# A change to a kernel

A Trainium2 kernel in raw Bass. Each change is traced through the code before it is run; then its result is given, and at the end why.

## The inputs

From the reference program:

~~~python
kernel_name = 'mk_flamingo_gated_d2_seqx_r4_d0dbe0'
~~~

The reference program's inputs, by name, type and shape:

~~~text
x: float32 [4, 512, 512]
ctx_512: float32 [4, 512, 128]
g_xattn: float32 [2]
g_ffn: float32 [2]
L0_ffn_w_gate: float32 [512, 8]
L0_ffn_w_gate_up: float32 [8, 512, 512]
L0_ffn_w_down: float32 [8, 256, 512]
L0_ffn_w_sh_gate_up: float32 [512, 2048]
L0_ffn_w_sh_down: float32 [1024, 512]
L1_ffn_gate_w: float32 [512, 32]
L1_ffn_wg: float32 [32, 512, 192]
L1_ffn_wu: float32 [32, 512, 192]
L1_ffn_wd: float32 [32, 192, 512]
L1_ffn_sg: float32 [512, 384]
L1_ffn_su: float32 [512, 384]
L1_ffn_sd: float32 [384, 512]
~~~

## The kernel

This version passes the check below. Parts that the changes do not touch are left out, as marked.

~~~python
from contextlib import ExitStack
import concourse.bass as bass
from concourse import mybir
ALU = mybir.AluOpType
ACT = mybir.ActivationFunctionType
AX = mybir.AxisListType
F32 = mybir.dt.float32
F32R = mybir.dt.float32r
I32 = mybir.dt.int32
P = 128
B, S, H = 4, 512, 512
TOK = B * S
TT = TOK // P
TPB = S // P
QH, KVH = 32, 8
D = H // QH
# ... lines 17 to 21 left out
LAG_MAX, LAG_NEG, LAG_EXP, LAG_OUT = 1, 2, 3, 4
TURN_NEG_AT, TURN_OUT_AT, TURN_AT, PV_AT = 1, 3, (6, 7, 10, 12), 2
COPY_OUT_AT, COPY_NEG_AT, COPY_TURN_AT, SCALE_AT = 1, 2, (4, 5, 6, 7), 4
def make_attention(nc, layer, t):
    x = t["x"]
    with ExitStack() as ctx:
        def sb(name, shape, dt=F32):
            return ctx.enter_context(nc.sbuf_tensor(f"{name}_{layer}", shape, dt))
        def sem(name):
            return t["sem"]("attn_" + name)
# ... lines 32 to 53 left out
        ctx_loaded, gate_loaded = sem("ctx_loaded"), sem("gate_loaded")
        x_loaded = [sem(f"x_loaded_{b}") for b in range(B)]
        ln_stats, ln_var, ln_rstd, ln_done = sem("ln_stats"), sem("ln_var"), sem("ln_rstd"), sem("ln_done")
        gate_ready, ctx_sorted, pool_set, filled = sem("gate_ready"), sem("ctx_sorted"), sem("pool_set"), sem("filled")
        q_hi, k_hi, stacked = sem("q_hi"), sem("k_hi"), sem("stacked")
        turned, turn_copied = sem("turned"), sem("turn_copied")
        max_scored, max_taken = sem("max_scored"), sem("max_taken")
        neg_hi, neg_split, neg_turned, neg_copied = sem("neg_hi"), sem("neg_split"), sem("neg_turned"), sem("neg_copied")
        neg_placed = [sem("neg_placed_even"), sem("neg_placed_odd")]
        scored, exped, v_ready, pv_done = sem("scored"), sem("exped"), sem("v_ready"), sem("pv_done")
        out_copied, out_turned = sem("out_copied"), sem("out_turned")
        recip_raw, recip_ready, out_read, x_added = sem("recip_raw"), sem("recip_ready"), sem("out_read"), sem("x_added")
# ... lines 66 to 79 left out
        def _(sp):
# ... lines 81 to 90 left out
            def step(it, k):
                u = stage(it, k, LAG_NEG)
                if u is None:
                    return
                par, slot = (k - LAG_NEG) % 2, (k - LAG_NEG) % RING
                sp.wait_ge(neg_copied, u + 1)
                for part in range(2):
                    dst = 48 + part
                    sp.dma_start(q_turned[dst:P:64, slot, :, :].bitcast(F32),
                                 neg_rows[part * G:(part + 1) * G, par, :].bitcast(F32)).then_inc(neg_placed[par], 16)
            steps(sp, step)
        @block.gpsimd
        def _(pool):
# ... lines 104 to 113 left out
            def stack(it, k):
# ... lines 115 to 123 left out
                pool.tensor_copy(q[:, :, 0:3:2, :], qx[:, :, None, :].to_broadcast([P, TPB * G, 2, D])).then_inc(q_hi, 1)
                pool.tensor_copy(kk[:, :, 4:6, :], kx[:, :, None, :].to_broadcast([P, TPB, 2, D])).then_inc(k_hi, 1)
# ... lines 126 to 155 left out
            def step(it, k):
                if isinstance(it, int) and it == 0 and k < B - 1:
                    root(k + 1)
                elif isinstance(it, int) and it == 0:
                    pool.wait_ge(ln_done, TT)
                put_v(it, k)
                stack(it, k + 1)
                add_x(it, k)
                if isinstance(it, int) and it == UNITS and k >= 1:
                    root(k - 1, B)
            steps(pool, step)
        @block.tensor
        def _(pe):
# ... lines 169 to 213 left out
            def score_for_max(it, k, c, h):
# ... lines 215 to 220 left out
                first = isinstance(it, int) and it + k - LAG_MAX == 0
# ... lines 222 to 225 left out
            def score_for_exp(it, k, c, pair):
# ... lines 227 to 232 left out
                first = isinstance(it, int) and it + k - lag == 0
# ... lines 234 to 240 left out
            def probs_times_v(it, k, c):
# ... lines 242 to 244 left out
                first = isinstance(it, int) and it + k - LAG_EXP == 0
# ... lines 246 to 254 left out
            def step(it, k):
                for slot in range(TPB * G):
                    c, h = slot // G, slot % G
                    if h == PV_AT:
                        probs_times_v(it, k, c)
                    score_for_max(it, k, c, h)
                    if slot == TURN_NEG_AT:
                        turn_neg(it, k)
                    if slot == TURN_OUT_AT:
                        turn_out(it, k)
                    for n in range(4):
                        if slot == TURN_AT[n]:
                            turn_q_or_k(it, k, n)
                    if h % 2 == 0:
                        score_for_exp(it, k, c + 1, h // 2)
            steps(pe, step)
        @block.scalar
        def _(act):
# ... lines 273 to 275 left out
            for b in range(B):
                ins = act.activation(ctx_unit[:, b * KVH:(b + 1) * KVH, :, :].rearrange("p g c d -> p c g d"),
                                     ctx_tok[:, b * TPB:(b + 1) * TPB, :].rearrange("p c (g d) -> p c g d", g=KVH),
                                     ACT.Copy)
            ins.then_inc(ctx_sorted, 1)
            def copy_neg(it, k):
                if (u := stage(it, k, LAG_NEG)) is None:
                    return
                act.wait_ge(neg_turned, u + 1)
                if not isinstance(it, int) or it + k - LAG_NEG >= 2:
                    par = (k - LAG_NEG) % 2
                    act.wait_ge(neg_placed[par], 16 * u + (0 if par == 0 else -16))
                act.activation(neg_rows[:, (k - LAG_NEG) % 2, :], turn_ps[0:2 * G, :], ACT.Copy).then_inc(neg_copied, 1)
            def copy_turned(it, k, n):
                if stage(it, k, 0) is None:
                    return
                act.wait_ge(turned, 4 * it + 4 * k + n + 1)
                if n == 0 and (not isinstance(it, int) or it + k >= RING):
                    act.wait_ge(pv_done, 4 * it + 4 * (k - RING + 1))
                dst = (q_turned if n < 2 else k_turned)[:, k, n % 2, :]
                act.activation(dst, turn_ps[:], ACT.Copy).then_inc(turn_copied, 1)
            def exp(it, k, c, pair):
                if (u := stage(it, k, LAG_EXP)) is None:
                    return
                first = isinstance(it, int) and it + k - LAG_EXP == 0
                act.wait_ge(scored, 2 * TPB * u + 2 * c + pair + 1)
                if not (first and c < 2):
                    act.wait_ge(pv_done, TPB * u + (c - 1))
                act.activation(probs[:, c % 2, pair, :, :], score_ps[:, pair, :, :], ACT.Exp,
                               scale=float(D) ** -0.5).then_inc(exped, 1)
            def copy_out(it, k):
                if (u := stage(it, k, LAG_OUT)) is None:
                    return
                act.wait_ge(pv_done, TPB * u + TPB)
                if not (isinstance(it, int) and it + k - LAG_OUT == 0):
                    act.wait_ge(out_turned, u + 0)
                act.activation(out_rows[:], out_ps[:], ACT.Copy).then_inc(out_copied, 1)
            def step(it, k):
                for n in range(2 * TPB):
                    exp(it, k, n // 2, n % 2)
                    if n == COPY_OUT_AT:
                        copy_out(it, k)
                    if n == COPY_NEG_AT:
                        copy_neg(it, k)
                    for turn in range(4):
                        if n == COPY_TURN_AT[turn]:
                            copy_turned(it, k, turn)
            steps(act, step)
        @block.vector
        def _(dve):
# ... lines 326 to 331 left out
            def moments(b, n=0):
# ... lines 333 to 340 left out
                dve.tensor_scalar(var, var, EPS, None, ALU.add).then_inc(ln_var, 1)
# ... lines 342 to 352 left out
            def take_max(it, k, c, heads):
                if (u := stage(it, k, LAG_MAX)) is None:
# ... lines 355 to 361 left out
            def split_neg(it, k):
                if (u := stage(it, k, LAG_MAX)) is None:
# ... lines 364 to 366 left out
                if not isinstance(it, int) or it + k - LAG_MAX >= 2:
# ... lines 368 to 373 left out
            def scale_out(it, k):
                if (u := stage(it, k, LAG_OUT)) is None:
# ... lines 376 to 378 left out
                if not (isinstance(it, int) and it + k - LAG_OUT == 0):
# ... lines 380 to 384 left out
                if not (isinstance(it, int) and it + k - LAG_OUT == 0):
                    dve.wait_ge(x_added, u + 0)
                dve.tensor_tensor(scaled[:], turned_out[:, :, 0:D],
                                  recip[:, :, None].to_broadcast([P, TPB * G, D]), ALU.mult).then_inc(out_read, 1)
            def step(it, k):
                if isinstance(it, int) and it == 0 and k < B - 1:
                    layernorm(k + 1)
                if isinstance(it, int) and it == UNITS and k >= 1:
                    dve.wait_ge(x_added, KVH * k)
                    moments(k - 1, B)
                for n in range(TPB * G):
                    take_max(it, k, n // G, (n % G,))
                    if n == SCALE_AT:
                        scale_out(it, k)
                split_neg(it, k)
            steps(dve, step)
# ... lines 401 to 407 stand in the diff
    HC = H // P
    FC = FS // P
    FK = 2
    FW = F // FK
# ... lines 412 to 417 left out
    with ExitStack() as ctx:
        def sb(name, shape, dt=F32):
            return ctx.enter_context(nc.sbuf_tensor(f"{name}_f{layer}", shape, dt))
        def sem(name):
            return t["sem"]("ffn_" + name)
        def soft_sem(name):
            return t["soft_sems"][layer][name]
        def dram(name, shape, dt=F32):
            return nc.dram_tensor(f"{name}_f{layer}", shape, dt, kind="Internal").ap()
# ... lines 427 to 433 stand in the diff
        x_parts = sb("x_parts", [P, 2, HC, S], F32R)
        w_router = sb("w_router", [P, HC, E])
        logits_T = sb("logits_T", [E, S])
        logits = sb("logits", [P, TT, E])
# ... lines 438 to 440 left out
            tile_hot = first_use.enter_context(nc.sbuf_tensor(f"tile_hot_f{layer}", [P, HOTS, 3, P], F32R))
        w_gu = sb("w_gu", [P, 2, HC, 2 * F])
        w_dn = sb("w_dn", [FW, 2, FK, H])
        zero_tile = sb("zero_tile", [P, H])
# ... lines 445 to 451 stand in the diff
        stat1, stat2 = sb("stat1", [P, TT]), sb("stat2", [P, TT])
        expert_base = sb("expert_base", [P, E])
        token_i, tile_i, count_i = sb("token_i", [P, TT], I32), sb("tile_i", [P, 1], I32), sb("count_i", [P, P], I32)
        token_f, tile_f, spare_f, count_f = sb("token_f", [P, TT]), sb("tile_f", [P, 1]), sb("spare_f", [P, 1]), sb("count_f", [P, P])
        code_i, part_i = sb("code_i", [P, TT, K], I32), sb("part_i", [P, TT, K], I32)
        slot_of, tile_of = sb("slot_of", [P, TT, K]), sb("tile_of", [P, TT, K])
        entry = sb("entry", [P, TT, K, 3], F32R)
        entry_w = sb("entry_w", [P, TT])
        tri, ones_m = sb("tri", [P, P]), sb("ones_m", [P, P])
# ... lines 461 to 470 stand in the diff
                return first_use.enter_context(nc.sbuf_tensor(f"{name}_f{layer}", shape, F32))
            w_sh_gate, w_sh_up = sb_first("w_sh_gate", [P, HC, FS]), sb_first("w_sh_up", [P, HC, FS])
            w_sh_down = sb_first("w_sh_down", [P, FC, H])
# ... lines 474 to 480 left out
        ln_stats, ln_var, ln_rstd, ln_done = sem("ln_stats"), sem("ln_var"), sem("ln_rstd"), sem("ln_done")
        weights_in, spare_stored, const_set = (sem(n) for n in ("weights_in", "spare_stored", "const_set"))
        router_in = sem("router_in")
        xh_stored = [sem("xh_stored_even"), sem("xh_stored_odd")]
        xt_turned, xt_copied, lT_done, lT_copied, l_turned, logits_in = (sem(n) for n in
            ("xt_turned", "xt_copied", "lT_done", "lT_copied", "l_turned", "logits_in"))
        shifted, activated, chain = sem("shifted"), sem("activated"), sem("chain")
        mask_ready, ranked, ranks_read, y0_added = sem("mask_ready"), sem("ranked"), sem("ranks_read"), sem("y0_added")
        sched_ready, sched_out, sched_in = sem("sched_ready"), sem("sched_out"), sem("sched_in")
        places_ready, slot_hot_made, tile_hot_made, hot_used = (sem(n) for n in
            ("places_ready", "slot_hot_made", "tile_hot_made", "hot_used"))
        table_ready = sem("table_ready")
        gu_done, silu_done, h_done, y_done, y_read = (sem(n) for n in ("gu_done", "silu_done", "h_done", "y_done", "y_read"))
        acc_set, expert_w = sem("acc_set"), sem("expert_w")
        in_cols, gathered, xg_turned, xg_copied = sem("in_cols"), [soft_sem("gathered_a"), soft_sem("gathered_b")], sem("xg_turned"), sem("xg_copied")
        egu_done, esilu_done, eh_done, eh_turned, eh_copied, ey_done, ey_copied = (sem(n) for n in
            ("egu_done", "esilu_done", "eh_done", "eh_turned", "eh_copied", "ey_done", "ey_copied"))
        gu_hi_done, gu_split, dn_hi_done, dn_split, xg_hi, eh_hi = (sem(n) for n in
# ... lines 499 to 508 stand in the diff
            sp.dma_start(w_router[:], t["w_router"].rearrange("(c p) e -> p c e", p=P)).then_inc(router_in, 16)
            sp.wait_ge(const_set, ZEROED)
            sp.dma_start(xh_rows[TOK:ROWS, :], zero_tile[:]).then_inc(spare_stored, 16)
            sp.dma_start(acc_rows[TOK:ROWS, :], zero_tile[:]).then_inc(acc_set, 16)
# ... lines 513 to 525 left out
            sp.wait_ge(sched_ready, 1)
            sp.dma_start(sched_dram, sched_i[:]).then_inc(sched_out, 16)
            sp.wait_ge(sched_out, 16)
            sp.dma_start(sched[0:1, 0:P, :].rearrange("a i c -> a (i c)"),
                         sched_dram.rearrange("(a i) c -> a (i c)", a=1)).then_inc(sched_in, 16)
            sp.wait_ge(y0_added, TPB)
            sp.dma_start(acc_rows[0:S, :].rearrange("(n p) d -> p n d", p=P), x[:, 0:TPB, :]).then_inc(acc_set, 16)
            for b in range(1, B):
                sp.wait_ge(y_read, TPB * b + TPB)
                sp.dma_start(acc_rows[b * S:(b + 1) * S, :].rearrange("(n p) d -> p n d", p=P),
# ... lines 536 to 539 left out
            with sp.Fori(1, E // 2) as pair:
                for half in range(2):
                    e = pair * 2 + half
                    sp.wait_ge(expert_w, 48 * e)
                    sp.nop(nofuse=True)
                    sp.wait_ge(gu_split, 2 * e - 2)
                    sp.nop(nofuse=True)
                    sp.wait_ge(dn_split, e - 1)
# ... lines 548 to 554 stand in the diff
                sp.wait_ge(result_out, 16)
        @block.gpsimd
        def _(pool):
            pool.wait_ge(ln_var, 1)
            pool.tensor_tensor(out=rstd[:, TT - TPB:TT], in0=mean_var[:, TT - TPB:TT, 1], in1=minus_half[:, TT - TPB:TT],
                               op=ALU.pow).then_inc(ln_rstd, 1)
            pool.memset(zero_tile[:], 0.0).then_inc(const_set, 1)
            pool.iota(tile_i[:], pattern=[[0, 1]], base=0, channel_multiplier=1).then_inc(const_set, 1)
            pool.iota(token_i[:], pattern=[[P, TT]], base=1, channel_multiplier=1).then_inc(const_set, 1)
            pool.iota(count_i[:], pattern=[[1, P]], base=0, channel_multiplier=0).then_inc(const_set, 1)
            pool.memset(tri[:], 1.0).then_inc(const_set, 1)
            pool.memset(ones_m[:], 1.0).then_inc(const_set, 1)
            pool.memset(ones_e[:], 1.0).then_inc(const_set, 1)
            pool.memset(reset_e[:], 1.0).then_inc(const_set, 1)
            pool.memset(reset_t[:], 1.0).then_inc(const_set, 1)
# ... lines 570 to 576 stand in the diff
            pool.affine_select(out=tri[:], in_=tri[:], compare_op=ALU.is_gt, fill=0.0, base=0,
# ... lines 578 to 584 stand in the diff
            pool.wait_ge(const_set, CONSTS)
            for f in range(FC):
                pool.wait_ge(silu_done, f + 1)
                pool.tensor_tensor(out=h_T[:, f, :], in0=silu_T[:, f % NBK, :], in1=h_T[:, f, :], op=ALU.mult
# ... lines 589 to 595 left out
            def add_y0(c):
                pool.wait_ge(y_read, c + 1)
                pool.tensor_tensor(out=x[:, c, :], in0=x[:, c, :], in1=y0(c), op=ALU.add).then_inc(y0_added, 1)
# ... lines 599 to 602 left out
                add_y0(c)
            for n in range(HOTS, PAIRS):
                slot_one_hot(n)
            pool.wait_ge(table_ready, 1)
# ... lines 607 to 652 stand in the diff
            def turn_batch(b):
                for c in range(TPB):
                    pe.wait_ge(ln_done, TPB * b + c + 1)
                    if not isinstance(b, int) or TPB * b + c >= 2:
                        pe.wait_ge(xt_copied, TPB * b + (c - 1))
                    for d in range(HC):
                        mm = pe.transpose(bank[:, c % 2, d * P:(d + 1) * P],
                                          xh[:, b % 2, c, d * P:(d + 1) * P], ident[:])
                    mm.then_inc(xt_turned, 1)
            def logits_batch(b):
                pe.wait_ge(router_in, 16)
                pe.wait_ge(xt_copied, TPB * b + TPB)
                if not isinstance(b, int) or b >= 1:
                    pe.wait_ge(lT_copied, b + 0)
                for d in range(HC):
                    mm = pe.matmul(bank[0:E, 2, :], w_router[:, d, :], xT[:, d, bass.ds(b * S, S)],
                                   start=(d == 0), stop=(d == HC - 1))
                mm.then_inc(lT_done, 1)
            def turn_logits(b):
                pe.wait_ge(lT_copied, b + 1)
                if not isinstance(b, int) or b >= 1:
                    pe.wait_ge(logits_in, b + 0)
                pe.nop(nofuse=True)
                for c in range(TPB):
                    mm = pe.transpose(bank[:, 3, c * E:(c + 1) * E], logits_T[:, c * P:(c + 1) * P], ident[0:E, 0:E])
# ... lines 678 to 690 left out
            def rank():
                pe.wait_ge(mask_ready, 1)
                pe.wait_ge(const_set, CONSTS)
                for o, m in ((6, tri), (7, ones_m)):
                    mm = pe.matmul(bank[:, o, 0:TT * E], m[:], mask[:].rearrange("p t e -> p (t e)"), start=True, stop=True)
                mm.then_inc(ranked, 1)
            def table_sum(n):
                pe.wait_ge(slot_hot_made, n + 1)
                pe.wait_ge(tile_hot_made, n + 1)
                mm = pe.matmul(bank[:, TABLE_BANK, 0:3 * P], slot_hot[:, n % HOTS, :],
# ... lines 701 to 703 left out
            def shared_gu(g, f):
# ... lines 705 to 707 left out
                for w, o in ((w_sh_gate, 0), (w_sh_up, 1)):
# ... lines 709 to 711 left out
                    for d in range(HC):
                        if g == 0:
                            mm = pe.matmul(bank[:, 2 * (n % NBK) + o, :], w[:, d, f * P:(f + 1) * P],
                                           xT[:, d, 0:S], start=(d == 0), stop=(d == HC - 1))
                            continue
                        for j, (w_part, x_part) in enumerate(PRODUCTS):
                            mm = pe.matmul(bank[:, 2 * (n % NBK) + o, :], w_sh_parts[:, o, w_part, d, :],
# ... lines 719 to 723 left out
                            elif d == HC - 1 and j == 2:
# ... lines 725 to 729 left out
            def shared_group(g):
# ... lines 731 to 737 left out
                for c in range(TPB):
                    if g > 0 or c >= 2:
                        pe.wait_ge(y_read, TPB * g + (c - 1))
                    for f in range(FC):
                        mm = pe.matmul(bank[:, 6 + c % 2, :], h_T[:, f, c * P:(c + 1) * P], w_sh_down[:, f, :],
# ... lines 743 to 747 left out
            def turn_x(i, half):
                if isinstance(i, int):
                    pe.wait_ge(gathered[half], 16 * (i // 2 + 1))
                else:
                    pe.wait_ge(gathered[half], 8 * i + (16 if half == 0 else 8))
                if not isinstance(i, int) or i >= 1:
                    pe.wait_ge(xg_copied, i + 0)
                for d in range(HC):
                    mm = pe.transpose(bank[:, 6, d * P:(d + 1) * P], xg[:, half, d * P:(d + 1) * P], ident[:])
                mm.then_inc(xg_turned, 1)
            def gate_up(i, half, e):
                pe.wait_ge(gu_split, 2 * e + 2)
                pe.wait_ge(xg_copied, i + 1)
                if not isinstance(i, int) or i >= 2:
                    pe.wait_ge(eh_done, i + (-1))
                n, par = 0, pe.snap(e % 2)
                for d in range(HC):
                    for x_part, w_part in PRODUCTS:
                        mm = pe.matmul(bank[:, half, 0:2 * F], xg_T[:, half, x_part, d, :],
                                       w_gu_parts[:, bass.ds(par, 1), w_part, d, :].rearrange("p a f -> p (a f)"),
# ... lines 768 to 770 left out
            def turn_h(i, half):
                pe.wait_ge(eh_done, i + 1)
                if not isinstance(i, int) or i >= 1:
# ... lines 774 to 777 left out
            def down(i, half, e, before=None):
                pe.wait_ge(eh_copied, i + 1)
                if before is not None:
                    pe.wait_ge(ey_copied, before)
                elif not isinstance(i, int) or i >= 2:
                    pe.wait_ge(ey_copied, i + (-1))
# ... lines 784 to 796 left out
            def step(i, half):
                e_down, e_next = expert_of(i - 2), expert_of(i + 1)
                turn_h(i - 1, 1 - half)
                turn_x(i + 2, half)
                down(i - 2, half, e_down)
                gate_up(i + 1, 1 - half, e_next)
            pe.wait_ge(sched_in, 16)
            turns = pe.value_load(turns_i[0:1, 0:1], min_val=4, max_val=64)
# ... lines 805 to 812 left out
            step(2, 0)
            turn_pairs = pe.value_load(turns_i[0:1, 3:4], min_val=1, max_val=31)
            with pe.Fori(0, turn_pairs) as pair:
                for i in range(3, 7):
                    step(pair * 4 + i, i % 2)
            left_over = pe.value_load(turns_i[0:1, 4:5], min_val=0, max_val=1)
            left_from = pe.value_load(turns_i[0:1, 5:6], min_val=4, max_val=124)
            with pe.If(left_over != 0):
                step(left_from + 3, 1)
                step(left_from + 4, 0)
            turn_h(turns * 2, 0)
            down(turns * 2 - 1, 1, expert_of(turns * 2 - 1), last_tiles(2))
            down(turns * 2, 0, expert_of(turns * 2), last_tiles(1))
        @block.scalar
        def _(act):
            def copy_batch(b):
                for c in range(TPB):
                    act.wait_ge(xt_turned, TPB * b + c + 1)
                    act.activation(xT[:, :, bass.ds(b * S + c * P, P)], bank[:, c % 2, :].rearrange("p (d m) -> p d m", d=HC),
                                   ACT.Copy).then_inc(xt_copied, 1)
            def copy_logits_T(b):
# ... lines 834 to 836 left out
                act.activation(logits_T[:], bank[0:E, 2, :], ACT.Copy).then_inc(lT_copied, 1)
            def copy_logits(b):
                act.wait_ge(l_turned, b + 1)
                act.activation(logits[:, b * TPB:(b + 1) * TPB, :].rearrange("p t e -> p (t e)"),
                               bank[:, 3, 0:TPB * E], ACT.Copy).then_inc(logits_in, 1)
# ... lines 842 to 851 left out
            if layer == 0:
                act.wait_ge(shifted, 1)
                act.activation(prob[:], above[:], ACT.Exp).then_inc(activated, 1)
# ... lines 855 to 857 left out
            def shared_x_hi(g):
                act.wait_ge(gu_done, g * FC)
                act.activation(x_parts[:, 0, :, :], xT[:, :, g * S:(g + 1) * S], ACT.Copy).then_inc(sx_hi, 1)
            def shared_w_hi(n):
                f = n % FC
                for o, w in ((0, w_sh_gate), (1, w_sh_up)):
                    act.wait_ge(gate_done if o == 0 else gu_done, n)
                    act.activation(w_sh_parts[:, o, 0, :, :], w[:, :, f * P:(f + 1) * P], ACT.Copy).then_inc(sw_hi, 1)
            def shared_silu(g, f):
# ... lines 867 to 870 left out
                if g == 0:
                    act.activation(h_T[:, f, :], bank[:, 2 * (n % NBK) + 1, :], ACT.Copy)
                act.activation(silu_T[:, n % NBK, :], bank[:, 2 * (n % NBK), :], ACT.Silu).then_inc(silu_done, 1)
# ... lines 874 to 879 left out
            for c in range(TPB):
                act.wait_ge(y_done, c + 1)
                act.activation(y0(c), bank[:, 6 + c % 2, :], ACT.Copy, scale=gate[:, 0:1]).then_inc(y_read, 1)
# ... lines 883 to 890 left out
            def split_of(i):
                return act.value_load(sched[0:1, bass.ds(i, 1), 1:2].rearrange("a i c -> a (i c)"), min_val=0, max_val=E - 1)
            def gu_hi(e, piece):
                act.wait_ge(expert_w, 48 * e + 48)
                par = e % 2 if isinstance(e, int) else act.snap(e % 2)
                rows = slice(piece * HC // 2, (piece + 1) * HC // 2)
                act.activation(w_gu_parts[:, bass.ds(par, 1), 0, rows, :].rearrange("p a d f -> p (a d f)"),
                               w_gu[:, bass.ds(par, 1), rows, :].rearrange("p a d f -> p (a d f)"), ACT.Copy
                               ).then_inc(gu_hi_done, 1)
            def dn_hi(e):
                par = e % 2 if isinstance(e, int) else act.snap(e % 2)
                act.activation(w_dn_parts[:, bass.ds(par, 1), 0, :, :].rearrange("p a f h -> p (a f h)"),
                               w_dn[:, bass.ds(par, 1), :, :].rearrange("p a f h -> p (a f h)"), ACT.Copy).then_inc(dn_hi_done, 1)
            def x_hi(i, half):
                act.wait_ge(xg_turned, i + 1)
                if not isinstance(i, int) or i >= 2:
                    act.wait_ge(egu_done, i + (-1))
                act.activation(xg_T[:, half, 0, :, :].rearrange("p d m -> p (d m)"), bank[:, 6, :], ACT.Copy).then_inc(xg_hi, 1)
            def h_hi(i, half, before=None):
                act.wait_ge(eh_turned, i + 1)
                if before is not None:
                    act.wait_ge(ey_done, before)
                elif not isinstance(i, int) or i >= 2:
                    act.wait_ge(ey_done, i + (-1))
                act.activation(hg_T[:, half, 0, :, :].rearrange("p f m -> p (f m)"), bank[0:FW, 7, 0:FK * P], ACT.Copy
                               ).then_inc(eh_hi, 1)
            def silu(i, half):
                act.wait_ge(egu_done, i + 1)
# ... lines 919 to 933 stand in the diff
                    gu_hi(late, 1)
                silu(i, half)
                h_hi(i - 1, 1 - half)
                x_hi(i + 2, half)
                e = split_of(i)
                with act.If(e != 0):
                    gu_hi(e, 0)
                y_out(i - 2, half)
                with act.If(late != 0):
                    dn_hi(late)
# ... lines 944 to 948 left out
            turns = act.value_load(turns_i[0:1, 0:1], min_val=4, max_val=64)
# ... lines 950 to 962 left out
            step(2, 0)
            with act.Fori(1, turns) as turn:
                step(turn * 2 + 1, 1)
# ... lines 966 to 973 stand in the diff
            for i in last:
                dve.bn_stats(stats[:, i, :], x[:, i, :]).then_inc(ln_stats, 1)
            dve.wait_ge(ln_stats, TPB)
            for i in last:
                dve.bn_aggr(mean_var[:, i, :], stats[:, i, :]).then_inc(ln_stats, 1)
            dve.wait_ge(ln_stats, 2 * TPB)
            dve.tensor_scalar(mean_var[:, TT - TPB:TT, 1], mean_var[:, TT - TPB:TT, 1], EPS, None, ALU.add).then_inc(ln_var, 1)
# ... lines 981 to 988 left out
            count = [0]
            def then(ins, signal=None, value=None):
                if signal is not None:
                    ins.then_inc(signal, 1)
                    dve.wait_ge(signal, value)
                    return
                count[0] += 1
                ins.then_inc(chain, 1)
                dve.wait_ge(chain, count[0])
            def over_e(a):
                return a[:, :, None].to_broadcast([P, TT, E])
            dve.wait_ge(const_set, CONSTS)
            if layer == 0:
                dve.wait_ge(logits_in, B)
                then(dve.tensor_reduce(stat1[:], logits[:], AX.X, ALU.max))
                dve.tensor_tensor(above[:], logits[:], over_e(stat1), ALU.subtract).then_inc(shifted, 1)
                dve.wait_ge(activated, 1)
                then(dve.tensor_reduce(stat1[:], prob[:], AX.X, ALU.add))
# ... lines 1007 to 1013 left out
            kth = top[:, :, K - 1:K].to_broadcast([P, TT, E])
            then(dve.tensor_tensor(above[:], prob[:], kth, ALU.is_gt))
            then(dve.tensor_tensor(tied[:], prob[:], kth, ALU.is_equal))
            then(dve.tensor_reduce(stat1[:], above[:], AX.X, ALU.add))
            then(dve.tensor_scalar(stat1[:], stat1[:], -1.0, float(K), ALU.mult, ALU.add))
            flat = "p t e -> p (t e)"
            then(dve.tensor_tensor_scan(tmp[:].rearrange(flat), reset_e[:].rearrange(flat), tied[:].rearrange(flat), 0.0,
                                        ALU.mult, ALU.add))
            then(dve.tensor_tensor(tmp[:], tmp[:], over_e(stat1), ALU.is_le))
            then(dve.tensor_tensor(tied[:], tied[:], tmp[:], ALU.mult))
            dve.tensor_tensor(mask[:], above[:], tied[:], ALU.add).then_inc(mask_ready, 1)
            then(dve.tensor_reduce(stat1[:], top[:, :, 0:K], AX.X, ALU.add))
            if layer == 1:
                then(dve.tensor_scalar(stat1[:], stat1[:], 1e-20, None, ALU.add))
            then(dve.reciprocal(stat2[:], stat1[:]))
            then(dve.tensor_scalar(stat2[:], stat2[:], gate[:, 0:1], None, ALU.mult))
            then(dve.tensor_tensor(weight[:], prob[:], over_e(stat2), ALU.mult))
            dve.wait_ge(ranked, 1)
            then(dve.tensor_copy(total_t[:], bank[:, 7, 0:TT * E].rearrange("p (t e) -> p e t", t=TT)), ranks_read, 1)
            flat_t = "p e t -> p (e t)"
# ... lines 1034 to 1040 stand in the diff
            then(dve.tensor_scalar(tiles_f[:], cnt_i[:], 1.0, None, ALU.max))
# ... lines 1042 to 1048 stand in the diff
            then(ins)
            then(dve.tensor_scalar(code_i[:], top_rows[:, :, 0:K], -1.0, None, ALU.add))
            then(dve.tensor_scalar(part_i[:], code_i[:], P - 1, None, ALU.bitwise_and))
            dve.tensor_copy(slot_of[:], part_i[:]).then_inc(places_ready, 1)
            then(dve.tensor_scalar(code_i[:], code_i[:], P.bit_length() - 1, None, ALU.logical_shift_right))
            then(dve.tensor_copy(tile_of[:], code_i[:]))
            then(dve.tensor_copy(entry[:, :, :, 0], token_f[:, :, None].to_broadcast([P, TT, K])))
            for k in range(K):
                then(dve.tensor_tensor(tmp[:], row1[:], top_rows[:, :, k:k + 1].to_broadcast([P, TT, E]), ALU.is_equal))
                then(dve.tensor_tensor(tmp[:], tmp[:], weight[:], ALU.mult))
                then(dve.tensor_reduce(entry_w[:], tmp[:], AX.X, ALU.add))
# ... lines 1060 to 1062 left out
            then(dve.tensor_scalar(before[:], ends_f[:], tile_f[:, 0:1], None, ALU.is_le))
            then(dve.tensor_tensor(before_n[:], before[:], tiles_f[:], ALU.mult))
            then(dve.tensor_reduce(ncol[:, 0:1], before[:], AX.X, ALU.add))
            then(dve.tensor_reduce(ncol[:, 1:2], before_n[:], AX.X, ALU.add))
            then(dve.tensor_scalar(next_e[:], ncol[:, 0:1], 1.0, None, ALU.add))
            then(dve.tensor_scalar(has_next[:], next_e[:], float(E), None, ALU.is_lt))
            then(dve.tensor_tensor(next_e[:], next_e[:], has_next[:], ALU.mult))
            then(dve.tensor_tensor(has_next[:], ncol[:, 1:2], tile_f[:], ALU.is_equal))
            then(dve.tensor_tensor(sched_f[:, 1:2], next_e[:], has_next[:], ALU.mult))
            then(dve.tensor_scalar(sched_f[:, 0:1], ncol[:, 0:1], float(E - 1), None, ALU.min))
            then(dve.tensor_scalar(turns_i[:, 0:1], ends_i[:, E - 1:E], 1, None, ALU.logical_shift_right))
            then(dve.tensor_scalar(turns_i[:, 1:2], turns_i[:, 0:1], 2.0, -1.0, ALU.mult, ALU.add))
            then(dve.tensor_scalar(turns_i[:, 2:3], turns_i[:, 0:1], 2.0, -2.0, ALU.mult, ALU.add))
            then(dve.tensor_scalar(turns_i[:, 3:4], turns_i[:, 0:1], -1.0, None, ALU.add))
# ... lines 1077 to 1083 stand in the diff
                    dve.wait_ge(hot_used, n - HOTS + 1)
                dve.scalar_tensor_tensor(tile_hot[:, n % HOTS, :, :], count_f[:, None, :].to_broadcast([P, 3, P]),
                                         tile_of[:, i, k:k + 1],
                                         entry[:, i, k, :, None].bitcast(F32).to_broadcast([P, 3, P]),
                                         ALU.is_equal, ALU.mult).then_inc(tile_hot_made, 1)
            def hots_of(n, o):
                first = ((n - FC) * 2 + o) * 3 * HC
                return range(min(PAIRS, first // EVERY), min(PAIRS, (first + 3 * HC) // EVERY))
# ... lines 1092 to 1100 left out
            def finish_table():
                dve.wait_ge(hot_used, PAIRS)
                part = tmp[:].rearrange("p t e -> p (t e)")[:, 0:P]
                then(dve.scalar_tensor_tensor(part, bank[:, TABLE_BANK, 0:P], 0.5, spare_f[:].to_broadcast([P, P]),
                                              ALU.is_lt, ALU.mult))
                then(dve.scalar_tensor_tensor(table_sb[:, 0:P, 0], bank[:, TABLE_BANK, 0:P], -1.0, part, ALU.add, ALU.add))
                then(dve.tensor_copy(table_sb[:, 0:P, 1], bank[:, TABLE_BANK, P:2 * P]))
                dve.tensor_tensor(table_sb[:, 0:P, 1], table_sb[:, 0:P, 1], bank[:, TABLE_BANK, 2 * P:3 * P], ALU.add
# ... lines 1109 to 1112 left out
            for n in range(FC, B * FC):
# ... lines 1114 to 1122 left out
                dve.tensor_tensor(h_T[:, f, :], silu_T[:, n % NBK, :], bank[:, 2 * (n % NBK) + 1, :], ALU.mult
# ... lines 1124 to 1132 left out
                for c in range(TPB):
# ... lines 1134 to 1137 left out
                    dve.scalar_tensor_tensor(xc, bank[:, 6 + c % 2, :], gate[:, 0:1], xc, ALU.mult, ALU.add).then_inc(y_read, 1)
            def split_of(i):
                return dve.value_load(sched[0:1, bass.ds(i, 1), 1:2].rearrange("a i c -> a (i c)"), min_val=0, max_val=E - 1)
            def gu_lo(e, piece):
                dve.wait_ge(gu_hi_done, 2 * e + (piece + 1))
                par = e % 2 if isinstance(e, int) else dve.snap(e % 2)
                rows = slice(piece * HC // 2, (piece + 1) * HC // 2)
                parts = w_gu_parts[:, bass.ds(par, 1), :, rows, :].rearrange("p a s d f -> p (a s) (d f)")
                dve.tensor_tensor(parts[:, 1, :], w_gu[:, bass.ds(par, 1), rows, :].rearrange("p a d f -> p (a d f)"),
                                  parts[:, 0, :].bitcast(F32), ALU.subtract).then_inc(gu_split, 1)
            def dn_lo(e):
                dve.wait_ge(dn_hi_done, e + 1)
                par = e % 2 if isinstance(e, int) else dve.snap(e % 2)
                parts = w_dn_parts[:, bass.ds(par, 1), :, :, :].rearrange("p a s f h -> p (a s) (f h)")
                dve.tensor_tensor(parts[:, 1, :], w_dn[:, bass.ds(par, 1), :, :].rearrange("p a f h -> p (a f h)"),
                                  parts[:, 0, :].bitcast(F32), ALU.subtract).then_inc(dn_split, 1)
            def x_lo(i, half):
                dve.wait_ge(xg_hi, i + 1)
                dve.tensor_tensor(xg_T[:, half, 1, :, :].rearrange("p d m -> p (d m)"), bank[:, 6, :],
                                  xg_T[:, half, 0, :, :].rearrange("p d m -> p (d m)").bitcast(F32), ALU.subtract
                                  ).then_inc(xg_copied, 1)
            def h_lo(i, half):
                dve.wait_ge(eh_hi, i + 1)
                dve.tensor_tensor(hg_T[:, half, 1, :, :].rearrange("p f m -> p (f m)"), bank[0:FW, 7, 0:FK * P],
                                  hg_T[:, half, 0, :, :].rearrange("p f m -> p (f m)").bitcast(F32), ALU.subtract
                                  ).then_inc(eh_copied, 1)
            def times_up(i, half):
                dve.wait_ge(esilu_done, i + 1)
                if not isinstance(i, int) or i >= 2:
                    dve.wait_ge(eh_turned, i + (-1))
                dve.tensor_tensor(h_tok[:, half, :], silu_g[:, half, :], bank[:, half, F:2 * F], ALU.mult).then_inc(eh_done, 1)
            def step(i, half):
                late = split_of(i - 1)
                with dve.If(late != 0):
                    gu_lo(late, 1)
                times_up(i, half)
                h_lo(i - 1, 1 - half)
                x_lo(i + 2, half)
                e = split_of(i)
                with dve.If(e != 0):
                    gu_lo(e, 0)
                with dve.If(late != 0):
                    dn_lo(late)
# ... lines 1181 to 1184 left out
            turns = dve.value_load(turns_i[0:1, 0:1], min_val=4, max_val=64)
# ... lines 1186 to 1198 left out
            step(2, 0)
            with dve.Fori(1, turns) as turn:
                step(turn * 2 + 1, 1)
                step(turn * 2 + 2, 0)
            h_lo(turns * 2, 0)
    return acc_rows
# ... lines 1205 to 1207 left out
def build_program(nc, arg, out):
    with ExitStack() as ctx:
# ... lines 1210 to 1218 left out
        soft_sems = [{name: ctx.enter_context(nc.semaphore(f"{name}_{layer}")) for name in SOFT_SEMS}
                     for layer in range(2)]
        sems = {}
        def sem(name):
            if name not in sems:
                sems[name] = ctx.enter_context(nc.semaphore(name))
            return sems[name]
# ... lines 1226 to 1236 left out
        shared = {"sem": sem, "soft_sems": soft_sems, "x": x, "ident": ident, "ident_r": ident_r, "gates": gates,
# ... lines 1238 to 1272 left out
~~~

## The check

Each version is built for the chip and then run in the instruction-level simulator with its race detector on. The run must end, and the outputs must be finite and agree with the reference within bounds. A version can fail by a data race, a semaphore race, a deadlock, NaN or inf, wrong values, a read of memory that it has not written, or a refusal by the build. The simulator fills memory that was never written with NaN and refuses most reads of bytes that still belong to an earlier tile.

## Change 1, to the kernel above

~~~diff
--- before.py
+++ after.py
@@ -401,7 +401,7 @@
             dve.wait_ge(x_added, UNITS)
 SCHED = P + 8
 PRODUCTS = ((0, 0), (0, 1), (1, 0))
-SOFT_SEMS = ("gathered_a", "gathered_b", "accumulated")
+SOFT_SEMS = ("gathered_a", "gathered_b", "accumulated_a", "accumulated_b")
 def make_ffn(nc, layer, t):
     x, gate = t["x"], t["gates"][:, 1:2]
     E, F, FS, K = t["E"], t["F"], t["FS"], t["K"]
@@ -427,7 +427,7 @@
         bank = ctx.enter_context(nc.psum_tensor(f"bank_f{layer}", [P, 8, 512], F32))
         xh_rows = dram("xh_rows", (ROWS, H))
         acc_rows = dram("acc_rows", (ROWS, H))
-        sched_dram = dram("sched_dram", (P, 2), I32)
+        sched_dram = dram("sched_dram", (P, 4), I32)
         stats, mean_var, rstd, minus_half = t["stats"], t["mean_var"], t["rstd"], t["minus_half"]
         with ExitStack() as first_use:
             xh = first_use.enter_context(nc.sbuf_tensor(f"xh_f{layer}", [P, 2, TPB, H], F32))
@@ -445,7 +445,6 @@
         table_sb = sb("table_sb", [P, SCHED, 2])
         prob, above, tied, tmp, weight, mask, row1 = (sb(n, [P, TT, E]) for n in
             ("prob", "above", "tied", "tmp", "weight", "mask", "row1"))
-        rank_f = sb("rank_f", [P, TT, E])
         reset_e = sb("reset_e", [P, TT, E])
         reset_t, total_t, cum_t = sb("reset_t", [P, E, TT]), sb("total_t", [P, E, TT]), sb("cum_t", [P, E, TT])
         top, top_rows = sb("top", [P, TT, 8]), sb("top_rows", [P, TT, 8])
@@ -461,10 +460,9 @@
         cnt_i, tiles_f, ends_f, ends_i = sb("cnt_i", [P, E], I32), sb("tiles_f", [P, E]), sb("ends_f", [P, E]), sb("ends_i", [P, E], I32)
         ones_e, before, before_n = sb("ones_e", [P, E]), sb("before", [P, E]), sb("before_n", [P, E])
         ncol, next_e, has_next = sb("ncol", [P, 2]), sb("next_e", [P, 1]), sb("has_next", [P, 1])
-        sched_f, sched_i, turns_i = sb("sched_f", [P, 2]), sb("sched_i", [P, 2], I32), sb("turns_i", [P, 6], I32)
-        sched = sb("sched", [1, SCHED, 2], I32)
+        sched_f, sched_i, turns_i = sb("sched_f", [P, 2]), sb("sched_i", [P, 4], I32), sb("turns_i", [P, 6], I32)
+        sched = sb("sched", [1, SCHED, 4], I32)
         idx_in, idx_out = sb("idx_in", [P, 2], I32), sb("idx_out", [P, 2], I32)
-        w_out = sb("w_out", [P, 2])
         xg, y_tok = sb("xg", [P, 2, H]), sb("y_tok", [P, 2, H])
         with ExitStack() as first_use:
             def sb_first(name, shape):
@@ -499,10 +497,11 @@
             ("gu_hi_done", "gu_split", "dn_hi_done", "dn_split", "xg_hi", "eh_hi"))
         sx_hi, sx_split, sw_hi, sw_split = sem("sx_hi"), sem("sx_split"), sem("sw_hi"), sem("sw_split")
         gate_done = sem("gate_done")
-        out_cols, accumulated, result_out = sem("out_cols"), soft_sem("accumulated"), sem("result_out")
+        out_cols, result_out = sem("out_cols"), sem("result_out")
+        accumulated = [soft_sem("accumulated_a"), soft_sem("accumulated_b")]
         def y0(c):
             return (y_tok if c < 2 else xg)[:, c % 2, :]
-        ZEROED, CONSTS = 12, 20
+        ZEROED, CONSTS = 13, 21
         block = ctx.enter_context(nc.Block())
         @block.sync
         def _(sp):
@@ -548,7 +547,9 @@
                     sp.nop(nofuse=True)
                     load_expert(e, half)
             turns = sp.value_load(turns_i[0:1, 0:1], min_val=4, max_val=64)
-            sp.wait_ge(accumulated, turns * 32 + 16)
+            sp.wait_ge(accumulated[0], turns * 16 + 16)
+            sp.nop(nofuse=True)
+            sp.wait_ge(accumulated[1], turns * 16)
             sp.nop(nofuse=True)
             if layer == 1:
                 sp.dma_start(t["out"], acc_rows[0:TOK, :]).then_inc(result_out, 16)
@@ -570,7 +571,8 @@
             pool.memset(table_sb[:, P:SCHED, 1:2], 0.0).then_inc(const_set, 1)
             pool.memset(sched[0:1, P:SCHED, 0:1], E - 1).then_inc(const_set, 1)
             pool.memset(sched[0:1, P:SCHED, 1:2], 0).then_inc(const_set, 1)
-            pool.wait_ge(const_set, 12)
+            pool.memset(sched[0:1, P:SCHED, 2:4], 16).then_inc(const_set, 1)
+            pool.wait_ge(const_set, ZEROED)
             pool.tensor_copy(tile_f[:], tile_i[:]).then_inc(const_set, 1)
             pool.tensor_copy(token_f[:], token_i[:]).then_inc(const_set, 1)
             pool.tensor_copy(count_f[:], count_i[:]).then_inc(const_set, 1)
@@ -578,7 +580,7 @@
                                pattern=[[1, P]], channel_multiplier=-1).then_inc(const_set, 1)
             pool.memset(reset_e[:, :, 0:1], 0.0).then_inc(const_set, 1)
             pool.memset(reset_t[:, :, 0:1], 0.0).then_inc(const_set, 1)
-            pool.wait_ge(const_set, 18)
+            pool.wait_ge(const_set, 19)
             pool.tensor_scalar(spare_f[:], tile_f[:], float(TOK + 1), None, ALU.add).then_inc(const_set, 1)
             pool.tensor_scalar(table_sb[:, P:SCHED, 0], zero_tile[:, 0:SCHED - P], tile_f[:, 0:1], float(TOK),
                                ALU.add, ALU.add).then_inc(const_set, 1)
@@ -607,46 +609,57 @@
             pool.wait_ge(spare_stored, 16)
             for half in range(2):
                 pool.wait_ge(xh_stored[half], 16 * (B // 2))
-            def gather(i, half):
+            def take_rows(i, half):
                 pool.tensor_copy(idx_in[:, half:half + 1], table_sb[:, bass.ds(i, 1), 0:1].rearrange("p a c -> p (a c)")
                                  ).then_inc(in_cols, 1)
+            def gather(i, half):
                 pool.wait_ge(in_cols, i + 1)
                 pool.nop(nofuse=True)
                 pool.indirect_dma_start(xg[:, half, :], None, xh_rows,
                                         bass.IndirectOffsetOnAxis(ap=idx_in[:, half:half + 1], axis=0)
                                         ).then_inc(gathered[half], 16)
-            def scatter(i, half, first=False):
-                pool.tensor_copy(w_out[:, half:half + 1], table_sb[:, bass.ds(i, 1), 1:2].rearrange("p a c -> p (a c)")
-                                 ).then_inc(out_cols, 1)
+            def put_rows(i, half):
                 pool.tensor_copy(idx_out[:, half:half + 1], table_sb[:, bass.ds(i, 1), 0:1].rearrange("p a c -> p (a c)")
                                  ).then_inc(out_cols, 1)
-                pool.wait_ge(out_cols, 2 * i + 2)
+            def landed(i, half):
+                return pool.value_load(sched[0:1, bass.ds(i, 1), 2 + half:3 + half].rearrange("a i c -> a (i c)"),
+                                       min_val=16, max_val=16 * (P // 2))
+            def scatter(i, half, before):
+                pool.wait_ge(out_cols, i + 1)
                 pool.wait_ge(ey_copied, i + 1)
-                if not first:
-                    pool.wait_ge(accumulated, 16 * i)
-                pool.nop(nofuse=True)
+                for sem_half, count in enumerate(before):
+                    pool.wait_ge(accumulated[sem_half], count)
+                    pool.nop(nofuse=True)
                 pool.indirect_dma_start(acc_rows, bass.IndirectOffsetOnAxis(ap=idx_out[:, half:half + 1], axis=0),
-                                        y_tok[:, half, :], None, compute_op=ALU.add).then_inc(accumulated, 16)
-            def step(i, half):
-                pool.wait_ge(xg_turned, i + 2)
-                gather(i + 3, 1 - half)
-                scatter(i - 2, half)
+                                        y_tok[:, half, :], None, compute_op=ALU.add).then_inc(accumulated[half], 16)
+            def step(i, half, before=None):
+                pool.wait_ge(xg_turned, i + 3)
+                gather(i + 4, half)
+                take_rows(i + 6, half)
+                scatter(i - 2, half, before if before is not None else (landed(i - 2, 0), landed(i - 2, 1)))
+                put_rows(i, half)
             pool.wait_ge(sched_in, 16)
             turns = pool.value_load(turns_i[0:1, 0:1], min_val=4, max_val=64)
-            gather(0, 0)
-            gather(1, 1)
-            for i in (2, 3, 4, 5):
-                pool.wait_ge(xg_turned, i - 1)
-                gather(i, i % 2)
+            for i in range(9):
+                if i >= 4:
+                    pool.wait_ge(xg_turned, i - 3)
+                if i >= 2:
+                    gather(i - 2, i % 2)
+                take_rows(i, i % 2)
+                if i < 2:
+                    put_rows(i, i)
             pool.wait_ge(acc_set, 16 * (B + 1))
-            scatter(0, 0, first=True)
-            with pool.Fori(1, turns) as turn:
+            scatter(0, 0, ())
+            put_rows(2, 0)
+            step(3, 1, (16,))
+            step(4, 0, (16, 16))
+            with pool.Fori(2, turns) as turn:
                 step(turn * 2 + 1, 1)
                 step(turn * 2 + 2, 0)
-            scatter(pool.value_load(turns_i[0:1, 1:2], min_val=7, max_val=127), 1)
-            scatter(turns * 2, 0)
-            for half in range(2):
-                pool.wait_ge(gathered[half], turns * 16 + 32)
+            scatter(turns * 2 - 1, 1, (landed(turns * 2 - 1, 0), landed(turns * 2 - 1, 1)))
+            scatter(turns * 2, 0, (landed(turns * 2, 0), landed(turns * 2, 1)))
+            pool.wait_ge(gathered[0], turns * 16 + 48)
+            pool.wait_ge(gathered[1], turns * 16 + 32)
         @block.tensor
         def _(pe):
             ident = t["ident"]
@@ -919,15 +932,12 @@
                 if not isinstance(i, int) or i >= 2:
                     act.wait_ge(eh_done, i + (-1))
                 act.activation(silu_g[:, half, :], bank[:, half, 0:F], ACT.Silu).then_inc(esilu_done, 1)
-            def y_out(i, half, before=None):
+            def y_out(i, half):
                 act.wait_ge(ey_done, i + 1)
-                act.wait_ge(out_cols, 2 * i + 2)
-                if before is not None:
-                    act.wait_ge(accumulated, 16 * before)
-                elif not isinstance(i, int) or i >= 2:
-                    act.wait_ge(accumulated, 16 * i + (-16))
-                act.activation(y_tok[:, half, :], bank[:, 2 + half, :], ACT.Copy, scale=w_out[:, half:half + 1]
-                               ).then_inc(ey_copied, 1)
+                if not isinstance(i, int) or i >= 2:
+                    act.wait_ge(accumulated[half], 8 * i + (-8 * half))
+                act.activation(y_tok[:, half, :], bank[:, 2 + half, :], ACT.Copy,
+                               scale=table_sb[:, bass.ds(i, 1), 1:2].rearrange("p a c -> p (a c)")).then_inc(ey_copied, 1)
             def step(i, half):
                 late = split_of(i - 1)
                 with act.If(late != 0):
@@ -966,8 +976,8 @@
                 step(turn * 2 + 2, 0)
             last = act.value_load(turns_i[0:1, 1:2], min_val=7, max_val=127)
             h_hi(turns * 2, 0, last)
-            y_out(turns * 2 - 1, 1, act.value_load(turns_i[0:1, 2:3], min_val=6, max_val=126))
-            y_out(turns * 2, 0, last)
+            y_out(turns * 2 - 1, 1)
+            y_out(turns * 2, 0)
         @block.vector
         def _(dve):
             last = range(TT - TPB, TT)
@@ -1034,7 +1044,7 @@
             then(dve.tensor_tensor_scan(cum_t[:].rearrange(flat_t), reset_t[:].rearrange(flat_t), total_t[:].rearrange(flat_t),
                                         0.0, ALU.mult, ALU.add))
             then(dve.tensor_tensor(total_t[:], cum_t[:], total_t[:], ALU.subtract))
-            then(dve.tensor_tensor(rank_f[:], bank[:, 6, 0:TT * E].rearrange("p (t e) -> p t e", t=TT),
+            then(dve.tensor_tensor(above[:], bank[:, 6, 0:TT * E].rearrange("p (t e) -> p t e", t=TT),
                                    total_t[:].rearrange("p e t -> p t e"), ALU.add), ranks_read, 2)
             then(dve.tensor_scalar(cnt_i[:], cum_t[:, :, TT - 1], float(P - 1), None, ALU.add))
             then(dve.tensor_scalar(cnt_i[:], cnt_i[:], P.bit_length() - 1, None, ALU.logical_shift_right))
@@ -1042,7 +1052,7 @@
             then(dve.tensor_tensor_scan(ends_f[:], ones_e[:], tiles_f[:], 0.0, ALU.mult, ALU.add))
             then(dve.tensor_tensor(expert_base[:], ends_f[:], tiles_f[:], ALU.subtract))
             then(dve.tensor_scalar(expert_base[:], expert_base[:], float(P), 1.0, ALU.mult, ALU.add))
-            then(dve.tensor_tensor(row1[:], rank_f[:], expert_base[:, None, :].to_broadcast([P, TT, E]), ALU.add))
+            then(dve.tensor_tensor(row1[:], above[:], expert_base[:, None, :].to_broadcast([P, TT, E]), ALU.add))
             then(dve.tensor_tensor(row1[:], row1[:], mask[:], ALU.mult))
             for i in range(TT):
                 ins = dve.max(top_rows[:, i, :], row1[:, i, :])
@@ -1077,7 +1087,11 @@
             then(dve.tensor_scalar(turns_i[:, 3:4], turns_i[:, 3:4], 1, None, ALU.logical_shift_right))
             then(dve.tensor_scalar(turns_i[:, 4:5], turns_i[:, 0:1], 1, 1, ALU.bitwise_and, ALU.bitwise_xor))
             then(dve.tensor_scalar(turns_i[:, 5:6], turns_i[:, 0:1], 2.0, -4.0, ALU.mult, ALU.add))
-            dve.tensor_copy(sched_i[:], sched_f[:]).then_inc(sched_ready, 1)
+            then(dve.tensor_scalar(sched_i[:, 2:3], ncol[:, 1:2], 1.0, None, ALU.add))
+            then(dve.tensor_copy(sched_i[:, 3:4], ncol[:, 1:2]))
+            then(dve.tensor_scalar(sched_i[:, 2:4], sched_i[:, 2:4], 1, 4, ALU.logical_shift_right, ALU.logical_shift_left))
+            then(dve.tensor_scalar(sched_i[:, 2:4], sched_i[:, 2:4], 16.0, None, ALU.max))
+            dve.tensor_copy(sched_i[:, 0:2], sched_f[:]).then_inc(sched_ready, 1)
             def tile_one_hot(n):
                 k, i = n // TT, n % TT
                 if n >= HOTS:
~~~

### Trace

1. Hunks in order.
- `SOFT_SEMS`: `accumulated` becomes two semaphores.
- `sched_dram` (P,2)→(P,4); `rank_f` removed; `sched_i`, `sched` widen to 4 columns; `w_out` removed.
- `accumulated` is a list; ZEROED 13, CONSTS 21.
- SP final wait is split over both semaphores.
- Pool: new memset of `sched[0:1, P:SCHED, 2:4]`; waits 13 and 19.
- Pool loop: index copies split off as `take_rows`/`put_rows`; scatter waits on values from `sched`; gathers run one tile further ahead; new prologue and tail.
- ACT `y_out`: scale read from `table_sb` at `bass.ds(i, 1)`; `out_cols` wait dropped; new `accumulated[half]` wait.
- DVE: `above` replaces `rank_f`; `sched_i[:, 2:4]` is computed.

2. `const_set`. Nine printed increments, one more implied by the old 12 (the `table_sb` and two `sched` memsets make 12), plus the new memset: 13. Six more give 19, two more 21. All three constants agree.

3. `above` reuse. Its last earlier reader is the `mask` add, which increments `mask_ready`; PE `rank` waits for that and DVE waits `ranked` before the write. ACT's Exp read precedes `activated`. The `ranks_read` wait orders the later `row1` read. `sched_i[:, 2:4]` is written by four chained `then` calls, so `sched_ready` fires after them. Shifts run int32 to int32; the float add and max into int32 have the form of `turns_i` arithmetic.

4. Pool prologue, in issue order: i=0: take 0, put 0; i=1: take 1, put 1; i=2: gather 0, take 2; i=3: gather 1, take 3; i=4: wait `xg_turned`≥1, gather 2, take 4; and so on to gather 6 (wait ≥5), take 8. `in_cols`≥i+1 covers take i, since takes are issued in index order. For `xg[:, half]` reuse, gather j waits `xg_turned`≥j−1, meaning turn_x(j−2) has finished reading. In the loop, step i waits i+3 for gather i+4, the same rule. `xg` is closed.

5. `idx_in`. At i=2 the sequence is:
`indirect_dma_start(xg[:, 0, :], ..., ap=idx_in[:, 0:1]).then_inc(gathered[0], 16)` and, as the very next Pool instruction, `pool.tensor_copy(idx_in[:, 0:1], table_sb[:, ds(2,1), 0:1])`.
Does anything order the DMA's read of `idx_in[:, 0:1]` before this overwrite? The only completion signal of the gather is `gathered[0]`. Pool waits on `gathered` only in the last two lines of its block. For i=2 and 3 there is not even an `xg_turned` wait; for i≥4 that wait stands before the gather and covers gather i−4, not gather i−2. The old code wrote `idx_in[half]` for tile j after `xg_turned`≥j−1, which follows PE's `gathered[half]` wait for tile j−2; that chain is gone.

6. Can queue order stand in? The Trainium skill, "GPSIMD Engine Reference", states that consecutive Pool instructions are no barrier between the Q7 cores: each core starts the next instruction once its share of the previous is done, and for SWDGE a pair of cores generates descriptors. The copy writes all 128 partitions from eight cores, so cores may overwrite their partitions while the pair still needs the indices of tile 0. At what moment the indices are fetched, the Trainium skill does not say; the ordering this gather gives is its semaphore. The write-after-read on `idx_in[:, 0:1]` is unordered, on the first gather, on every schedule, and again in every `step` (`gather(i + 4, half)` then `take_rows(i + 6, half)`).

7. `idx_out`. `scatter(0, 0, ())` reads `idx_out[:, 0:1]`, and `put_rows(2, 0)` overwrites it next with no wait on `accumulated[0]`. In `step`, scatter(i−2) is followed directly by `put_rows(i, half)`. The same unordered pair, met later than step 5.

8. Scatter against scatter on `acc_rows`. With s = `ncol[:, 1]`, the first tile of the expert: even count 16·((s+1)>>1), odd count 16·(s>>1), at least 16. For s=5: even tiles 0,2,4 give 48, odd tiles 1,3 give 32; all earlier experts' scatters have landed. Tiles of one expert hold distinct tokens, but spare rows TOK+partition appear in every part-filled or empty tile. Within one expert only the last tile is part-filled; a tile past the last expert has s equal to the total and waits for all real tiles. Scatter 1 waits for scatter 0; scatter 2 for 0 and 1. With one semaphore per half, scatter i waits `ey_copied`≥i+1, which follows y_out(i)'s wait for scatter i−2, so one DMA is in flight per semaphore.

9. `y_out` wait: 8i−8·half. i=2: 16 on even, scatter 0. i=3: 16 on odd, scatter 1. i=2T (T = turns): 16T, scatters 0..2T−2. This protects `y_tok[:, half]`. The scale read of `table_sb`: `ey_done`(i) follows gather i, which followed Pool's `table_ready` wait, so the DVE writes are ordered. The scale is now a [P,1] fp32 pointer at a register offset; whether the build accepts that, the Trainium skill does not say.

10. Deadlock in the loop. Pool step i needs turn_x(i+2) from PE step i, which needs gather i+2 (Pool step i−2, or the prologue) and turn_h(i−1). Scatter(i−2) needs y_out(i−2), needing down(i−2) in PE step i and scatter i−4 from Pool step i−2. Every dependence points backwards. In the prologue, gather 6 needs turn_x(4) in PE `step(2, 0)`, before scatter 0 is issued; that step's down(0) and ACT's y_out(0) have no `accumulated` wait. The PE and ACT prologues are left out.

11. Final counts. The last step is i=2T: gathers up to 2T+4. Even tiles 0..2T+4 number T+3, giving 16T+48; odd 1..2T+3 number T+2, giving 16T+32. Both match. Scatters: even 0..2T give 16T+16, odd give 16T; SP matches. Last PE step 2T turns tile 2T+2, so `xg_turned` reaches 2T+3, exactly the wait. The largest take is 2T+6 = 134 at T=64, below SCHED=136, and rows 128..135 are filled by Pool. `landed` at most reads row 128, set to 16 by the new memset.

12. Weighing. Counts, bounds and waits on `xg`, `y_tok` and `acc_rows` close. The overwrite of `idx_in` straight after the gather that reads it has no ordering line and occurs on every run at the first gather; `idx_out` repeats it later. A build refusal of the register-offset scale is possible but unsupported by any printed line. The forecast is a data race on `idx_in[:, 0:1]`, unless the detector counts the index read as finished at issue on the Pool queue.

Verdict before the run: it fails with a data race (chance of passing: 33 in 100).

### Result

The version failed with a data race.

~~~text
RaceCondition: Single-core race (core 0)
WRITE(idx_in_f0) without proper synchronization with prior op READ(idx_in_f0) that updates gathered_a_0 to 16, but this WRITE only waited on gathered_a_0 >= 0.
Prior Instruction I-3018 :  PL DMACopy out=[dt.float32@xg_f0_set:[[1024, 128], [1, 512]]] in=[dt.float32@xh_rows_f0_set:[[512, 2176], [1, 512]], dt.int32@idx_in_f0_set:[[2, 128], [1, 1]], R[Pool_last_index_3016]] queue=qPoolDynamic mode=Copy oob_is_err=True cce_op=AluOpType.bypass single_packet=False ant_dge_precooked=False  update:S[gathered_a_0]+=16
Current Instruction I-3019 :  PL TensorCopy out=[dt.int32@idx_in_f0_set:[[2, 128], [1, 1]]] in=[dt.float32@table_sb_f0_set+4:[[272, 128], [1, 1]]]  update:S[ffn_in_cols]++1
~~~

## Why change 1 failed

Another version passed the same check. Against the failing version (the hunks that bear on the fault; 2 others are left out):

~~~diff
--- before.py
+++ after.py
@@ -633,30 +633,41 @@
                 pool.indirect_dma_start(acc_rows, bass.IndirectOffsetOnAxis(ap=idx_out[:, half:half + 1], axis=0),
                                         y_tok[:, half, :], None, compute_op=ALU.add).then_inc(accumulated[half], 16)
             def step(i, half, before=None):
+                pool.wait_ge(gathered[half], 8 * i + (32 - 8 * half))
+                pool.nop(nofuse=True)
+                take_rows(i + 4, half)
+                if not isinstance(i, int) or i >= 4:
+                    pool.wait_ge(accumulated[half], 8 * i + (-16 - 8 * half))
+                    pool.nop(nofuse=True)
+                put_rows(i - 2, half)
                 pool.wait_ge(xg_turned, i + 3)
                 gather(i + 4, half)
-                take_rows(i + 6, half)
                 scatter(i - 2, half, before if before is not None else (landed(i - 2, 0), landed(i - 2, 1)))
-                put_rows(i, half)
             pool.wait_ge(sched_in, 16)
             turns = pool.value_load(turns_i[0:1, 0:1], min_val=4, max_val=64)
-            for i in range(9):
-                if i >= 4:
-                    pool.wait_ge(xg_turned, i - 3)
+            for i in range(7):
                 if i >= 2:
-                    gather(i - 2, i % 2)
+                    pool.wait_ge(gathered[i % 2], 16 * (i // 2))
                 take_rows(i, i % 2)
-                if i < 2:
-                    put_rows(i, i)
+                if i >= 2:
+                    pool.wait_ge(xg_turned, i - 1)
+                gather(i, i % 2)
+            put_rows(0, 0)
             pool.wait_ge(acc_set, 16 * (B + 1))
             scatter(0, 0, ())
-            put_rows(2, 0)
             step(3, 1, (16,))
             step(4, 0, (16, 16))
             with pool.Fori(2, turns) as turn:
                 step(turn * 2 + 1, 1)
                 step(turn * 2 + 2, 0)
-            scatter(turns * 2 - 1, 1, (landed(turns * 2 - 1, 0), landed(turns * 2 - 1, 1)))
+            i = pool.value_load(turns_i[0:1, 1:2], min_val=7, max_val=127)
+            pool.wait_ge(accumulated[1], pool.value_load(turns_i[0:1, 2:3], min_val=6, max_val=126) * 8)
+            pool.nop(nofuse=True)
+            put_rows(i, 1)
+            scatter(i, 1, (landed(i, 0), landed(i, 1)))
+            pool.wait_ge(accumulated[0], turns * 16)
+            pool.nop(nofuse=True)
+            put_rows(turns * 2, 0)
             scatter(turns * 2, 0, (landed(turns * 2, 0), landed(turns * 2, 1)))
             pool.wait_ge(gathered[0], turns * 16 + 48)
             pool.wait_ge(gathered[1], turns * 16 + 32)
~~~

The message names the pair. I-3018 is `gather(0, 0)`, which reads `idx_in[:, 0:1]` and takes `gathered_a_0` to 16. I-3019 is `take_rows(2, 0)`: its source `table_sb_f0_set+4` is row 2, column 0, at two elements a row. At i=2 the prologue issues `gather(i - 2, i % 2)` and then `take_rows(i, i % 2)` with no wait between them.

The deciding rule comes from the message: the gather's index read counts as finished only at its semaphore's 16. The original kernel wrote the indices of tile j after `xg_turned` ≥ j−1, which follows PE's `gathered[half]` wait for tile j−2.

The repair is a cure. `pool.wait_ge(gathered[i % 2], 16 * (i // 2))` asks for 16 before take 2. In `step`, `8 * i + (32 - 8 * half)` gives 48 at i=3 (gathers 1, 3, 5) before take 7.

The `idx_out` overwrite was not reported, but the passing version removes it too. `8 * i + (-16 - 8 * half)` gives 16 at i=4, so scatter 0 lands before `put_rows(2, 0)`.

A chip may be harmed, with tile 2's rows gathered for tile 0 (not run). The Trainium skill, "GPSIMD Engine Reference", says consecutive Pool instructions are no barrier between cores. It does not say when the indices are read.

The trace in hindsight. Step 5 decided it, naming the pair the message reports.

Step 2's "one more implied by the old 12" is false. Nine increments plus three printed memsets make 12, and none is implied. Its totals 13, 19 and 21 hold.

The result settles step 12's doubt: the detector does not count the index read as finished at issue. It also settles step 9's: the build accepts the register-offset scale, since the race was found in the run that follows the build. Step 7's `idx_out` pair is not run, since the check stopped earlier.

Step 10 rested on the left-out PE and ACT prologues. Step 3 rested on left-out DVE lines for layer 1.

To carry over. When the copy that fills an indirect DMA's index column is moved, find the previous gather or scatter that reads that column. Check that a wait on its completion semaphore, direct or through another engine, stands before the new write.
